# A change to a kernel

A Trainium2 kernel in raw Bass. Each change is traced through the code before it is run; then its result is given, and at the end why.

## The inputs

From the reference program:

~~~python
kernel_name = 'mk_flamingo_gated_d4_seqx_r8_1bf298'
~~~

The reference program's inputs, by name, type and shape:

~~~text
x: float32 [1, 1024, 128]
ctx_1024: float32 [1, 6404, 128]
mask_Bx1xS2_bf1: bool [1, 1, 6404]
g_xattn: float32 [4]
g_ffn: float32 [4]
L0_xattn_Wq: float32 [128, 128]
L0_xattn_bq: float32 [128]
L0_xattn_Wk: float32 [128, 128]
L0_xattn_bk: float32 [128]
L0_xattn_Wv: float32 [128, 128]
L0_xattn_bv: float32 [128]
L0_xattn_Wo: float32 [128, 128]
L0_xattn_bo: float32 [128]
L0_ffn_q_node_w: float32 [15, 128]
L0_ffn_q_node_b: float32 [15]
L0_ffn_q_w1: float32 [16, 128, 64]
L0_ffn_q_b1: float32 [16, 64]
L0_ffn_q_w2: float32 [16, 64, 128]
L0_ffn_q_b2: float32 [16, 128]
L0_ffn_k_node_w: float32 [15, 128]
L0_ffn_k_node_b: float32 [15]
L0_ffn_k_w1: float32 [16, 128, 64]
L0_ffn_k_b1: float32 [16, 64]
L0_ffn_k_w2: float32 [16, 64, 128]
L0_ffn_k_b2: float32 [16, 128]
L0_ffn_v_node_w: float32 [15, 128]
L0_ffn_v_node_b: float32 [15]
L0_ffn_v_w1: float32 [16, 128, 64]
L0_ffn_v_b1: float32 [16, 64]
L0_ffn_v_w2: float32 [16, 64, 128]
L0_ffn_v_b2: float32 [16, 128]
L1_xattn_Wq: float32 [128, 128]
L1_xattn_Wkv: float32 [128, 256]
L1_xattn_Wout: float32 [128, 128]
L1_xattn_bout: float32 [128]
L1_ffn_router_w: float32 [128, 14]
L1_ffn_rms_w: float32 [14, 128]
L1_ffn_w1: float32 [14, 128, 256]
L1_ffn_w2: float32 [14, 256, 128]
L1_ffn_rms_w_s: float32 [2, 128]
L1_ffn_w1_s: float32 [2, 128, 256]
L1_ffn_w2_s: float32 [2, 256, 128]
L2_xattn_Wq: float32 [128, 128]
L2_xattn_bq: float32 [128]
L2_xattn_Wk: float32 [128, 128]
L2_xattn_bk: float32 [128]
L2_xattn_Wv: float32 [128, 128]
L2_xattn_bv: float32 [128]
L2_xattn_ln_gamma: float32 [128]
L2_xattn_ln_beta: float32 [128]
L2_ffn_Wg: float32 [8, 128, 512]
L2_ffn_Wu: float32 [8, 128, 512]
L2_ffn_Wd: float32 [8, 512, 128]
L3_xattn_Wq: float32 [128, 128]
L3_xattn_bq: float32 [128]
L3_xattn_Wk: float32 [128, 128]
L3_xattn_bk: float32 [128]
L3_xattn_Wv: float32 [128, 128]
L3_xattn_bv: float32 [128]
L3_xattn_Wo: float32 [128, 128]
L3_xattn_bo: float32 [128]
L3_ffn_w_router: float32 [128, 8]
L3_ffn_wi: float32 [8, 128, 512]
L3_ffn_wo: float32 [8, 512, 128]
~~~

## The kernel

This version passes the check below. Parts that the changes do not touch are left out, as marked.

~~~python
from contextlib import ExitStack
import concourse.bass as bass
from concourse import mybir
F32 = mybir.dt.float32
BF16 = mybir.dt.bfloat16
F32R = mybir.dt.float32r
I32 = mybir.dt.int32
U8 = mybir.dt.uint8
ALU = mybir.AluOpType
ACT = mybir.ActivationFunctionType
X_AXIS = mybir.AxisListType.X
P = 128
S = 1024
D = 128
NT = S // P
CTX = 6404
H = 16
HD = D // H
NC = -(-CTX // P)
LAST = CTX - (NC - 1) * P
TC = 3
# ... lines 22 to 27 stand in the diff
PIECES = PARTS * HD
PROD = PARTS * PIECES
SROWS = PROD + 1 + PARTS
HALF = P // 2
T8 = H // 2
SCALE = float(HD) ** -0.5
# ... lines 34 to 36 left out
VC = HD + 1
ATT = ("L0", "L1", "L3")
NSW = 4
# ... lines 40 to 43 left out
        self.eng, self.sem, self.n = eng, sem, 0
    def __call__(self, ins):
        ins.then_inc(self.sem, 1)
        self.n = self.n + 1
        self.eng.wait_ge(self.sem, self.n)
# ... lines 49 to 62 stand in the diff
        for _qh in range(2):
            _nx = (NT // 2) * (_qh + 1) if ATT[_a] == "L1" else 0
            SWEEPS.append(Sweep(len(SWEEPS), _a, _hh, _qh, _nx, SWEEPS))
def flamingo_decoder(nc, t, out, ks, v_scr, q_scr, m_scr, row_scr):
    with ExitStack() as ctx:
        def sb(name, shape, dt=F32):
            return ctx.enter_context(nc.sbuf_tensor(name, shape, dt))
        def sem(name):
            return ctx.enter_context(nc.semaphore(name))
# ... lines 72 to 77 stand in the diff
        head_of = sb("head_of", [P, 32], BF16)
        stair = sb("stair", [P, P], BF16)
        upper = sb("upper", [P, P], BF16)
        ones_row = sb("ones_row", [1, P])
        zero_one = sb("zero_one", [P, 2, P])
# ... lines 83 to 90 left out
        wo = sb("wo", [P, 3, D])
# ... lines 92 to 105 left out
        kparts = sb("kparts", [P, PARTS, TC, 3, P], F32R)
        gram = sb("gram", [P, D + 1])
        sum_bk = sb("sum_bk", [P, D])
# ... lines 109 to 114 stand in the diff
        mask_f = sb("mask_f", [64, P])
        mask_fill = sb("mask_fill", [64, 2, P])
# ... lines 117 to 127 left out
        with nc.sbuf_tensor("q_parts", [P, PARTS, S], F32R) as q_parts:
            pass
        accs = sb("accs", [P, 4, S])
# ... lines 131 to 134 left out
        bound_row = sb("bound_row", [1, H])
        bound_max = sb("bound_max", [1, 1])
        flag = sb("flag", [1, 3], I32)
        with nc.sbuf_tensor("wide", [P, H, S], BF16) as wide:
# ... lines 139 to 147 stand in the diff
        kparts2 = [kparts[:, :, :, :, :], spare[:, 0:at_v].bitcast(F32R).rearrange("p (s c a k) -> p s c a k", s=PARTS, c=TC, a=3)]
        v_next2 = [v_next[:, :, :, :, :], spare[:, at_v:at_v + TC * 2 * H * VC].rearrange("p (c a h v) -> p c a h v", c=TC, a=2, h=H)]
        at_c = [TC * (D + 1) * i for i in range(UNROLL)]
        c_in = [c_in0[:, :, :]] + [spare2[:, o:o + TC * (D + 1)].rearrange("p (c d) -> p c d", c=TC) for o in at_c[:-1]]
        c_T = [c_T0[:, :], spare2[:, at_c[-1]:at_c[-1] + TW]]
        rden = sb("rden", [P, NT, H])
# ... lines 154 to 161 stand in the diff
        w_in = sem("w_in")
        wv_in = sem("wv_in")
        b_in = sem("b_in")
        w_late = sem("w_late")
        rows_in = sem("rows_in")
        rows_ready = sem("rows_ready")
        rows_out = sem("rows_out")
# ... lines 169 to 186 left out
        v_final = sem("v_final")
# ... lines 188 to 202 left out
        qn_ps = sem("qn_ps")
        bound_ready = sem("bound_ready")
# ... lines 205 to 211 stand in the diff
        acc_ev = sem("acc_ev")
# ... lines 213 to 217 left out
        mx_in = [sem(f"mx_in{a}") for a in range(3)]
# ... lines 219 to 223 left out
        mx_out = [sem(f"mx_out{a}") for a in range(3)]
# ... lines 225 to 228 left out
        def by_head(ap):
# ... lines 230 to 235 stand in the diff
            return qs[:, T8 // 2 * (u // 8) + u % 4, 512 * i:512 * i + 512]
        def norm_stats(chain, src):
            v = nc.vector
            for n in range(NT):
                last = v.bn_stats(ln_st[:, n, :], src[:, n, :])
# ... lines 241 to 245 left out
        def norm(dve, chain, src, dst, j, done=None, stats=True):
# ... lines 247 to 278 left out
        NODES, LEAVES, DEPTH = 15, 16, 4
        HC = LEAVES * 64 // P
# ... lines 281 to 284 left out
        probs_flat = probs[:, :, :, :].rearrange("p i e n -> p (i e n)")
# ... lines 286 to 289 left out
        B1_AT, RMS_AT = 3 * NODES, 3 * NODES + 3 * HC
# ... lines 291 to 299 stand in the diff
        qkv = [accs[:, n, :] for n in range(3)]
        v_tok = accs[:, 3, :]
        prob_q = [probs_flat[:, S * i:S * i + S] for i in range(2)]
        prob_T = [probs_flat[:, S * (2 + i):S * (3 + i)] for i in range(2)]
# ... lines 304 to 307 left out
        E1, E1S, HID1 = 14, 2, 256
        E2, E3, HID3, CAP = 8, 8, 512, 64
        rw1 = sb("rw1", [P, E1])
        rw3 = sb("rw3", [P, E3])
# ... lines 312 to 322 stand in the diff
        l2bq = sb("l2bq", [P, 1])
        gamma_b = sb("gamma_b", [P, 2, D])
        moe_acc = kf[:, :]
        moe_hid = [probs_flat, accs_flat]
# ... lines 327 to 404 left out
        def moe_sp(sp, m, parts, then=None):
# ... lines 406 to 458 left out
        def const_pool(g, chain):
# ... lines 460 to 465 left out
                         allow_small_or_imprecise_dtypes=True))
# ... lines 467 to 473 stand in the diff
        def between_pool(pool, a):
            if a == 1:
                m = MOE[0]
                pool.wait_ge(f_cols, 1)
                def scale(e, i, loads):
                    pool.wait_ge(e_in[i], loads)
                    nc.gpsimd.tensor_tensor(eA[i][:, 0:HID1], eA[i][:, 0:HID1],
                                             cols_w[:, bass.ds(e + RMS_AT, 1)].to_broadcast([P, HID1]), ALU.mult).then_inc(e_scaled, 1)
# ... lines 482 to 488 left out
                nc.gpsimd.tensor_tensor(flat, flat, mask_T[:, 0:NC].unsqueeze(2).to_broadcast([P, NC, H * VC]), ALU.mult).then_inc(v_final, 1)
        def moe_pe(pe, m, hT):
            te = nc.tensor
            def up(e, i, loads, first=False):
                pe.wait_ge(e_in[i], loads)
                if m.scaled:
                    pe.wait_ge(e_scaled, e + 1)
                for k in range(m.units):
                    c, half = divmod(k, 2)
# ... lines 498 to 506 left out
            def down(e, i, loads, first=False):
# ... lines 508 to 514 left out
                for n in range(NT):
                    for c in range(m.chunks):
                        last = te.matmul(PS[:, 6 + n // 4, n % 4 * P:n % 4 * P + P], moe_hid[i][:, S * c + P * n:S * c + P * n + P],
                                         eC[i][:, P * c:P * c + P], start=(c == 0 and (m.gated or (first and n % 4 == 0))), stop=True,
                                         skip_group_check=True)
# ... lines 520 to 545 left out
        def moe_dve(dve, m):
            v = nc.vector
            def mul(e, i):
                if not m.up:
                    return
                for k in range(m.units):
                    c, half = divmod(k, 2)
# ... lines 553 to 585 left out
        def router_dve(dve, chain, n_e, i):
# ... lines 587 to 599 left out
            for s, src in ((s1, pr), (s2, lg)):
# ... lines 601 to 605 left out
                if s is s1:
# ... lines 607 to 612 stand in the diff
            chain(v.tensor_tensor(b3, ps, node_b[:, :].unsqueeze(1).to_broadcast([P, NT, 3 * NODES]), ALU.add))
            chain(v.tensor_scalar(b3, b3, 0.0, None, ALU.is_ge))
            for l in range(DEPTH):
                w = 2 ** l
                dst = leaf[:, :, 0:LEAVES] if l == DEPTH - 1 else paths[l + 1][:, :, :]
                dst = dst.rearrange("p m (w s) -> p m w s", s=2)
# ... lines 619 to 653 left out
        def fff_act(act):
            sc = nc.scalar
# ... lines 656 to 659 left out
            for u in range(3 * 2 * HC):
# ... lines 661 to 664 left out
                col = B1_AT + HC * net + k // 2
# ... lines 666 to 829 left out
        def between_pe(pe, a):
# ... lines 831 to 856 left out
            if a == 2:
# ... lines 858 to 863 left out
                te.matmul(c2, ones[:, :], egate[:, :, 0:E3], start=True, stop=False)
                te.matmul(c2, tri[:, :], egate[:, :, E3:2 * E3], start=False, stop=True).then_inc(r_cum, 1)
                moe_pe(pe, MOE[2], xT)
        def xk_part(i, c):
# ... lines 868 to 874 stand in the diff
        MAX_OUT = 16 * (PARTS + 2) + KEYS_IN
        USES = [(NTILE + 1) // 2, NTILE // 2]
        STORES = 16 * PARTS * 2
# ... lines 878 to 886 left out
        def _(sp):
            ctx_rows = t["ctx_1024"][0]
            def load_ctx(j, off, n=TC):
                sp.dma_start(c_in[off % UNROLL][:, 0:n, 0:D],
                             ctx_rows[bass.ds(at(j, off, TW, 0), n * P), :].rearrange("(c p) d -> p c d", p=P)).then_inc(c_loaded[off % UNROLL], 16)
# ... lines 892 to 900 left out
            def k_step(j, off, ahead=TC):
                b = off % 2
                for c, done in enumerate((k_act, k_low)):
                    sp.wait_ge(done, at(j, off, 3, 3))
                    for e in range(2):
                        sp.dma_start(key_scr[bass.ds(at(j, off, TC, 0), TC), :, e, c].rearrange("c a d t k -> (d t) (c a) k"),
                                     kparts2[b][HALF * e:HALF * e + HALF, c].bitcast(F32).rearrange("p c a k -> p (c a) k")).then_inc(k_out[b], 16)
# ... lines 908 to 920 left out
            for a in range(3):
                def load_keys(b, c, hh, done):
                    for e in range(2):
                        parts = key_scr[bass.ds(c, 1), a, e, :, :, hh * (T8 // 2):(hh + 1) * (T8 // 2), :].rearrange("c s d t k -> (c s d) (t k)")
                        sp.dma_start(kr[b][HALF * e:HALF * e + PROD, :, :].bitcast(F32).rearrange("r t k -> r (t k)"),
# ... lines 926 to 936 stand in the diff
                        sp.wait_ge(k_low, 3 * NTILE + i + 1)
                        for c in range(PARTS):
# ... lines 939 to 961 stand in the diff
                    sp.wait_ge(mx_out[a], 16 * PARTS)
# ... lines 963 to 969 stand in the diff
                    if s.w % NSW == 0 and ATT[a] == "L1":
# ... lines 971 to 989 stand in the diff
                between_sp(sp, a, load_values)
# ... lines 991 to 994 left out
        def _(pool):
# ... lines 996 to 1028 left out
            g.memset(zero_one[:, 1, :], 1.0)
            chain(g.memset(valid[:, :], 1.0))
            chain(g.affine_select(out=valid[:, :], in_=valid[:, :], compare_op=ALU.is_ge, fill=0.0,
                                  base=CTX - 1, pattern=[[-1, P]], channel_multiplier=-P))
# ... lines 1033 to 1039 stand in the diff
                chain(g.memset(one_row[HALF * e + PROD:HALF * e + PROD + 1, :], 1.0))
            for c in range(PARTS):
                for r in range(PARTS):
                    at_r = PIECES * c + HD * r
                    dst = pick[:, c].rearrange("p t (e x) -> p t e x", e=2)[:, :, :, at_r:at_r + HD]
# ... lines 1045 to 1053 left out
            for a in range(3):
                pool.wait_ge(v_final, a + 1)
                if ATT[a] == "L1":
                    pool.wait_ge(xv_ready, 1)
# ... lines 1058 to 1075 stand in the diff
            sc = nc.scalar
            chain = Chain(act, act_c)
            for a in (0, 2):
                for i, n in ((1, "bk"), (0, "bq")):
                    src = t[f"{ATT[a]}_xattn_{n}"].rearrange("(t e d o) -> e d t o", t=T8, e=2, o=1)
                    for e in range(2):
                        act.dma_start(bqk[HALF * e:HALF * e + HALF, i, a:a + 1], src[e], allow_slow_non_contiguous=True).then_inc(b_in, 16)
            for i, n in ((0, "L0_xattn_bv"), (2, "L3_xattn_bv"), (3, "L2_xattn_bk"), (4, "L2_xattn_bv")):
                act.dma_start(b5[:, i, :], t[n].partition_broadcast(P)).then_inc(b_in, 16)
            def k_step(j, off, first=False, last=False):
                b = off % 2
                buffer_out(act, k_out, STORES, j, off)
                for a in range(3):
# ... lines 1089 to 1093 left out
                    sc.activation(ksq[:, a, :], PS[:, 1 + a, 0:TW], ACT.Square, bias=bqk[:, 1, a:a + 1]).then_inc(k_act, 1)
                    if a == 0 and not last:
                        rows(j, off + 1, first)
            def rows(j, off, first=False):
# ... lines 1098 to 1100 left out
                sc.activation(c_T[off % 2], PS[:, 0, 0:TW], ACT.Copy).then_inc(ct_ready, 1)
# ... lines 1102 to 1108 left out
            act.dma_start(mask_u8[NC - 1:NC, 0:LAST], mask[(NC - 1) * P:CTX].unsqueeze(0)).then_inc(rows_in, 16)
            act.dma_start(c_last[0:LAST, 0:D], t["ctx_1024"][0][(NC - 1) * P:CTX, :]).then_inc(rows_in, 16)
            act.dma_start(x[:, :, :], t["x"][0].rearrange("(n p) d -> p n d", p=P)).then_inc(x_in, 16)
# ... lines 1112 to 1118 stand in the diff
                for i, n in enumerate(("g_xattn", "g_ffn")):
                    act.dma_start(gates_raw[:, 4 * i:4 * i + 4], t[n].partition_broadcast(P)).then_inc(w_late, 16)
            def constant_rows():
# ... lines 1122 to 1127 stand in the diff
                for i in range(2):
                    act.dma_start(rows_of[i, 0:NC], mask_fill[0:NC, i, :].unsqueeze(1).to_broadcast([NC, T8 // 2, P])).then_inc(rows_out, 16)
            with act.Fori(0, ROUNDS) as j:
# ... lines 1131 to 1140 left out
            for a in range(3):
                ln_act(act, 2 * a + (a == 2) * 2)
                if ATT[a] == "L1":
                    for i in range(2):
                        act.wait_ge(k_ps, 3 * NTILE + i + 1)
# ... lines 1146 to 1150 left out
                        sc.activation(ksq[:, :, :].rearrange("p a k -> p (a k)")[:, cols], PS[:, 4 + i, :], ACT.Square).then_inc(k_act, 1)
                for i in range(2):
# ... lines 1153 to 1155 left out
                    sc.activation(qsq[:, cols], PS[:, 2 + i, :], ACT.Square, bias=bqk[:, 0, a:a + 1]).then_inc(q_act, 1)
                for u in range(0, QU, 2):
                    act.wait_ge(qc_ps, QU * a + u + 1)
                    sc.activation(q_rows(u), PS[:, u % 4, :], ACT.Identity, bias=one_row[:, 0:1]).then_inc(qc_act, 1)
                if a == 0:
# ... lines 1161 to 1180 stand in the diff
        @block.tensor
        def _(pe):
            te = nc.tensor
            pe.wait_ge(ident_ready, 1)
            def rows(j, off, last=False):
# ... lines 1186 to 1190 left out
                for c in range(TC):
                    src = c_last[:, 0:D] if last and c == TC - 1 else c_in[b][:, c, 0:D]
# ... lines 1193 to 1201 left out
            def k_step(j, off, first=False, last=False, before_last=False):
# ... lines 1203 to 1219 left out
                for c in range(TC):
                    src = c_last[:, :] if last and c == TC - 1 else c_in[off % UNROLL][:, c, :]
# ... lines 1222 to 1237 left out
            for a in range(3):
# ... lines 1239 to 1272 left out
                if a == 0:
# ... lines 1274 to 1280 left out
                    te.transpose(PS[:, 1, 0:96], rows_w[0:96, :], ident[0:96, 0:96]).then_inc(f_cols_ps, 1)
# ... lines 1282 to 1284 left out
                    pe.wait_ge(kn_ev, NTILE)
# ... lines 1286 to 1293 left out
                with pe.If(need_max > 0):
                    def max_scores(c, hh, q0, first=False, xc=None):
                        pe.wait_ge(mx_in[a], KEYS_IN * c + (KEYS_IN * (q0 // 4) + KEYS_IN))
                        for r in range(4):
                            if not (first and hh == 0 and r < 2):
                                pe.wait_ge(mx_red[a], 4 * c + (q0 + r - 1))
                            for e in range(2):
                                for n in range(0 if xc is None else xc, NT):
# ... lines 1302 to 1308 stand in the diff
                    nx = NT if a == 1 else 0
                    for hh in range(2):
                        q0 = 4 * hh * (NC + nx)
                        max_scores(0, hh, q0, first=True)
                        with pe.Fori(1, NC) as c:
                            max_scores(c, hh, q0)
                        for xc in range(nx):
                            max_scores(NC + xc, hh, q0, xc=xc)
                    pe.wait_ge(mx_red[a], 8 * (NC + nx))
                    pe.wait_ge(mx_run[a], 8 * (NC + nx) - 8)
# ... lines 1319 to 1384 stand in the diff
                    last = te.transpose(PS[:, n // 4, n % 4 * P:n % 4 * P + P], att[:, n, :], ident[:, :])
# ... lines 1386 to 1394 left out
        def _(dve):
# ... lines 1396 to 1403 left out
            def k_step(j, off, first=False):
                b = off % 2
                buffer_out(dve, v_out, 16, j, off)
                for c in range(TC):
                    dve.wait_ge(v_ps, at(j, off, TC, c + 1))
                    bank = 4 + (off + c) % 2
# ... lines 1410 to 1443 left out
            for a in range(3):
# ... lines 1445 to 1502 left out
                with dve.If(need_max > 0):
                    def reduce_scores(c, hh, q0, first=False, xc=0):
                        for r in range(4):
# ... lines 1506 to 1509 left out
                            if first:
                                v.reduce_max(run, ps, X_AXIS).then_inc(mx_red[a], 1)
                                dve.wait_ge(mx_red[a], 4 * c + (q0 + r + 1))
                            else:
                                v.reduce_max(new, ps, X_AXIS).then_inc(mx_red[a], 1)
                                dve.wait_ge(mx_red[a], 4 * c + (q0 + r + 1))
                                v.tensor_tensor(run, run, new, ALU.max).then_inc(mx_run[a], 1)
                                dve.wait_ge(mx_run[a], 4 * c + (q0 - 4 * hh - 3 + r))
                    nx = NT if a == 1 else 0
                    for hh in range(2):
                        q0 = 4 * hh * (NC + nx)
# ... lines 1521 to 1527 left out
                    v.tensor_scalar(mneg[:, :], PS[:, 0, 0:P], -1.0, None, ALU.mult).then_inc(mx_run[a], 1)
                    dve.wait_ge(mx_run[a], n0 + 1)
                    v.tensor_copy(mparts[:, 0, :], mneg[:, :]).then_inc(mx_run[a], 1)
                    dve.wait_ge(mx_run[a], n0 + 2)
# ... lines 1532 to 1542 stand in the diff
                add_to_x(dve, (0, 1, 3)[a], PS[:, 2:4, :].rearrange("p b n -> p (b n)"), y_ps, a + 1, k)
# ... lines 1544 to 1557 left out
    v_scr = nc.dram_tensor("values", (P, NC, 2, H * VC), F32, kind="Internal").ap()
# ... lines 1559 to 1564 left out
~~~

## The check

Each version is built for the chip and then run in the instruction-level simulator with its race detector on. The run must end, and the outputs must be finite and agree with the reference within bounds. A version can fail by a data race, a semaphore race, a deadlock, NaN or inf, wrong values, a read of memory that it has not written, or a refusal by the build. The simulator fills memory that was never written with NaN and refuses most reads of bytes that still belong to an earlier tile.

## Change 1, to the kernel above

~~~diff
--- before.py
+++ after.py
@@ -22,6 +22,10 @@
 NTILE = NC // TC
 TW = TC * P
 UNROLL = 4
+FULL = NC - 1
+BODY = 2 * TC
+ROUNDS_S = FULL // TC
+RING = 6
 SPLIT = 3
 KROWS = SPLIT * HD
 PARTS = 2
@@ -49,14 +53,16 @@
 class Sweep:
     def __init__(self, w, a, hh, qh, nx, before):
         self.w, self.a, self.hh, self.qh, self.nx = w, a, hh, qh, nx
-        self.n = NC + nx
+        self.n = FULL + nx
         self.chunks = sum(s.n for s in before)
-        self.pairs = 4 * self.chunks
-        self.groups = 2 * self.chunks
-        self.ring = [sum(-(-(s.n - b) // TC) for s in before) for b in range(TC)]
-        self.aligned = all(s.n % TC == 0 for s in before[-1:])
+        self.quads = 2 * self.chunks
+        self.groups = 4 * self.chunks
+    def buf(self, c):
+        return (self.chunks + c) % TC
+    def uses(self, c):
+        return (self.chunks + c) // TC
     def seen(self, c):
-        return max(0, P * (c - NC - 4 * self.qh))
+        return max(0, P * (c - FULL - 4 * self.qh))
 SWEEPS = []
 for _a in range(len(ATT)):
     for _hh in range(2):
@@ -72,6 +78,7 @@
         PS = ctx.enter_context(nc.psum_tensor("PS", [P, 8, 512], F32))
         key_scr = nc.dram_tensor("key_pieces", (NC + NT, 3, 2, PARTS, HD, T8, P), F32, kind="Internal").ap()
         max_scr = nc.dram_tensor("maximum_pieces", (PARTS, P, P), F32, kind="Internal").ap()
+        wo_scr = nc.dram_tensor("output_rows", (3, P, D), F32, kind="Internal").ap()
         strip_scr = nc.dram_tensor("mask_strips", (2, NC + NT, T8 // 2 * P), F32, kind="Internal").ap()
         ident = sb("ident", [P, P])
         ident_b = sb("ident_b", [P, P], BF16)
@@ -109,6 +116,8 @@
         n_bv = sb("n_bv", [1, D])
         gram_v = sb("gram_v", [P, D])
         vs = sb("vs", [P, NC + NT, H, VC])
+        with nc.sbuf_tensor("p_left", [P, 512], F32) as p_left:
+            pass
         v_next = sb("v_next", [P, TC, 2, H, VC])
         kmax = sb("kmax", [P, NTILE + 2])
         mask_u8 = sb("mask_u8", [64, P], U8)
@@ -139,9 +148,11 @@
             pass
         qs = sb("qs", [P, T8, S], F32R)
         kr = [sb(f"kr{b}", [P, T8 // 2, P], F32R) for b in range(TC)]
-        vr = [sb(f"vr{b}", [P, H // 2, 32]) for b in range(TC)]
-        probs = sb("probs", [P, 4, 2, 512])
-        prob = [probs[:, i] for i in range(4)]
+        vr = [sb(f"vr{b}", [P, 32 * (H // 2) + 16]) for b in range(TC)]
+        k_left = sb("k_left", [P, T8 * P + P + 32], F32R)
+        v_left = sb("v_left", [P, 2, P])
+        probs = sb("probs", [P, RING, 2, 512])
+        prob = [probs[:, i] for i in range(RING)]
         spare = probs[:, :, :, :].rearrange("p i e n -> p (i e n)")
         spare2 = accs[:, :, :].rearrange("p g n -> p (g n)")
         at_v = PARTS * 3 * TW
@@ -154,8 +165,8 @@
         att, att_T = xn, xT
         run_max = sb("run_max", [P, H, NT])
         new_max = sb("new_max", [P, 2 * NT])
-        mneg = sb("mneg", [P, P])
-        mparts = sb("mparts", [P, PARTS, P], F32R)
+        mneg = spare[:, 0:P]
+        mparts = spare[:, P:P + PARTS * P].bitcast(F32R).rearrange("p (c k) -> p c k", c=PARTS)
         ident_ready = sem("ident_ready")
         first_const = sem("first_const")
         const_ready = sem("const_ready")
@@ -205,7 +216,12 @@
         bound_in = sem("bound_in")
         flag_ready = sem("flag_ready")
         kr_in = [sem(f"kr_in{b}") for b in range(TC)]
+        left_in = sem("left_in")
+        wo_out = sem("wo_out")
         v_copied = sem("v_copied")
+        left_ready = sem("left_ready")
+        left_done = sem("left_done")
+        left_used = sem("left_used")
         s_ready = sem("s_ready")
         p_ready = sem("p_ready")
         pv_done = sem("pv_done")
@@ -230,6 +246,9 @@
             return ap.rearrange("p (t e d) -> p e d t", t=T8, e=2)
         def edt(ap):
             return ap.rearrange("p (e d t) -> p e d t", e=2, d=HD)
+        def left_blocks(rows, e, hh):
+            start = T8 // 2 * P * hh + LAST * e
+            return rows[:, start:start + T8 // 2 * (P + 32)].rearrange("r (t x) -> r t x", x=P + 32)[:, :, 0:LAST]
         QU = 2 * T8
         def q_rows(u):
             i = u // 4 % 2
@@ -291,9 +310,15 @@
         node_b = sb("node_b", [P, 3 * NODES])
         leaf_b2 = sb("leaf_b2", [96, 3, D])
         leaf_sel = sb("leaf_sel", [96, HC, P], BF16)
-        bits = sb("bits", [P, NT * 3, NODES])
-        paths = [None] + [sb(f"path{l}", [P, NT * 3, 2 ** l]) for l in range(1, DEPTH)]
-        leaf = sb("leaf", [P, NT * 3, 32])
+        used = 4096
+        def scratch(shape):
+            nonlocal used
+            n = shape[0] * shape[1]
+            used += n
+            return probs_flat[:, used - n:used].rearrange("p (a b) -> p a b", b=shape[1])
+        bits = scratch([NT * 3, NODES])
+        paths = [None] + [scratch([NT * 3, 2 ** l]) for l in range(1, DEPTH)]
+        leaf = scratch([NT * 3, 32])
         leaf_T = wide32[0:96, 6 * S:7 * S]
         leaf_Tb = wide32[0:96, 7 * S:7 * S + S // 2].bitcast(BF16)
         hid = [probs_flat[:, 512 * r:512 * r + 512] for r in range(4)]
@@ -312,11 +337,7 @@
         countdown = sb("countdown", [P, LEAVES])
         tri = sb("tri", [P, P])
         ones = sb("ones", [P, P])
-        logit = sb("logit", [P, NT, E1])
-        rprob = sb("rprob", [P, NT, E1])
-        work = sb("work", [P, NT, E1])
-        sel1 = sb("sel1", [P, NT, E1])
-        sel2 = sb("sel2", [P, NT, E1])
+        logit, rprob, work, sel1, sel2 = (scratch([NT, E1]) for _ in range(5))
         egate = sb("egate", [P, NT, E1 + E1S])
         rmax = sb("rmax", [P, NT])
         rsum = sb("rsum", [P, NT])
@@ -467,7 +488,6 @@
             chain(g.memset(ones[:, :], 1.0))
             chain(g.affine_select(out=tri[:, :], in_=ones[:, :], compare_op=ALU.is_ge, fill=0.0,
                                   base=0, pattern=[[1, P]], channel_multiplier=-1))
-            g.memset(leaf[:, :, :], 0.0)
             g.memset(rows_w[:, :], 0.0)
             g.memset(leaf_b2[:, :, :], 0.0)
             chain(g.memset(egate[:, :, E1:E1 + E1S], 1.0))
@@ -607,6 +627,7 @@
                     chain(v.scalar_tensor_tensor(lg, s1, -2.0, pr, ALU.mult, ALU.add))
         def fff_dve(dve, chain):
             v = nc.vector
+            v.memset(leaf[:, :, :], 0.0)
             dve.wait_ge(f_node, 1)
             ps = PS[:, 2, 0:NT * 3 * NODES].rearrange("p (n m) -> p n m", n=NT)
             b3 = bits[:, :, :].rearrange("p (n m) k -> p n (m k)", n=NT)
@@ -868,7 +889,8 @@
             return kparts[:, c].rearrange("p c a k -> p (c a k)")[:, 512 * i:512 * i + 512]
         def at(j, off, per, add):
             return off * per + add if j is None else j * (UNROLL * per) + (off * per + add)
-        ROWS_OUT = 16 * (2 * TC + 1 + 2)
+        ROWS_OUT = 16 * (2 * TC + 4 + 1 + 2)
+        LEFT_IN = 16 * (8 + 4 + 16)
         KEYS_IN = 16 * 3
         BIASES_IN = 16 * (8 + 4)
         ROWS_IN = 16 * 3
@@ -926,11 +948,30 @@
                                      parts.unsqueeze(0).to_broadcast([PARTS, PIECES, T8 // 2 * P])).then_inc(done, 16)
                     row = strip_scr[a // 2, bass.ds(c, 1), :].to_broadcast([2, T8 // 2 * P])
                     sp.dma_start(kr[b][PROD:PROD + HALF + 1:HALF, :, :].bitcast(F32).rearrange("r t k -> r (t k)"), row).then_inc(done, 16)
+                def load_left(hh):
+                    for e in range(2):
+                        for r in range(PARTS):
+                            rows = slice(HALF * e + PIECES * r, HALF * e + PIECES * r + PIECES)
+                            src = key_scr[NC - 1, a, e, :, :, T8 // 2 * hh:T8 // 2 * hh + T8 // 2, 0:LAST].rearrange("s d t k -> (s d) t k")
+                            sp.dma_start(left_blocks(k_left[rows, :].bitcast(F32), e, hh), src).then_inc(left_in, 16)
+                        src = strip_scr[a // 2, NC - 1:NC, :].rearrange("c (t k) -> c t k", k=P)[:, :, 0:LAST]
+                        sp.dma_start(left_blocks(k_left[HALF * e + PROD:HALF * e + PROD + 1, :].bitcast(F32), e, hh), src).then_inc(left_in, 16)
+                def load_left_values():
+                    for head in range(H):
+                        hh, h = divmod(head, H // 2)
+                        row = 32 * (h // 2) + LAST * (h % 2)
+                        col = 32 * (h % 4) + 16 * (h // 4)
+                        sp.dma_start(v_left[row:row + LAST, hh, col:col + VC], vs[0:LAST, NC - 1, head, :]).then_inc(left_in, 16)
+                first = SWEEPS[4 * a]
                 for b in range(2):
                     sp.wait_ge(k_out[b], KEYS_OUT[b] + (STORES if a > 1 else 0))
                 sp.wait_ge(rows_out, ROWS_OUT)
                 for c in range(TC):
-                    load_keys(c, c, 0, kr_in[c])
+                    load_keys(first.buf(c), c, 0, kr_in[first.buf(c)])
+                if a:
+                    sp.wait_ge(left_used, NSW * a)
+                for hh in range(2):
+                    load_left(hh)
                 if ATT[a] == "L1":
                     for i in range(2):
                         sp.wait_ge(k_act, 3 * NTILE + i + 1)
@@ -939,23 +980,26 @@
                             for e in range(2):
                                 sp.dma_start(key_scr[NC + 4 * i:NC + 4 * i + 4, 1, e, c].rearrange("c d t k -> (d t) c k"),
                                              xk_part(i, c)[HALF * e:HALF * e + HALF, :].bitcast(F32).rearrange("p (c k) -> p c k", c=4)).then_inc(k_out[i], 16)
+                sp.wait_ge(v_final, a + 1)
+                load_left_values()
                 sp.wait_ge(bound_ready, a + 1)
                 sp.dma_start(bound_row[0:1, :], bound[32 * a:32 * a + H, 0:1]).then_inc(bound_in, 16)
                 sp.wait_ge(flag_ready, a + 1)
                 need_max = sp.value_load(flag[0:1, a:a + 1], min_val=0, max_val=1)
                 with sp.If(need_max > 0):
-                    sp.wait_ge(kr_in[0], KEYS_IN * (SWEEPS[4 * a].ring[0] + 1))
+                    home = first.buf(0)
+                    sp.wait_ge(kr_in[home], KEYS_IN * (first.uses(0) + 1))
                     for hh in range(2):
                         q0 = 4 * hh * (NC + (NT if a == 1 else 0))
                         if hh:
                             sp.wait_ge(mx_ps[a], q0)
-                        load_keys(0, 0, hh, mx_in[a])
+                        load_keys(home, 0, hh, mx_in[a])
                         with sp.Fori(1, NC) as c:
                             sp.wait_ge(mx_ps[a], q0 + 4 * c)
-                            load_keys(0, c, hh, mx_in[a])
+                            load_keys(home, c, hh, mx_in[a])
                         for c in range(NC, NC + (NT if a == 1 else 0)):
                             sp.wait_ge(mx_ps[a], q0 + 4 * c)
-                            load_keys(0, c, hh, mx_in[a])
+                            load_keys(home, c, hh, mx_in[a])
                     sp.wait_ge(mx_dve[a], 1)
                     for c in range(PARTS):
                         sp.dma_start(max_scr[c], mparts[:, c, :].bitcast(F32)).then_inc(mx_out[a], 16)
@@ -963,7 +1007,7 @@
                     for e in range(2):
                         src = max_scr.rearrange("c (t e n) k -> e c t (n k)", t=T8, e=2)[e]
                         sp.dma_start(qs[HALF * e + PROD + 1:HALF * e + SROWS, :, :].bitcast(F32), src).then_inc(mx_out[a], 16)
-                    load_keys(0, 0, 0, mx_out[a])
+                    load_keys(home, 0, 0, mx_out[a])
                     sp.wait_ge(mx_out[a], MAX_OUT)
                 sp.end_ifs()
                 for s in SWEEPS[4 * a:4 * a + 4]:
@@ -971,19 +1015,21 @@
                         for b in range(2):
                             sp.wait_ge(k_out[b], KEYS_OUT[b] + STORES)
                     for c in range(TC if s.w % NSW else 0):
-                        sp.wait_ge(s_ready, s.pairs + (4 * c - 8 if s.aligned else 0))
-                        load_keys(c, c, s.hh, kr_in[c])
-                    with sp.Fori(1, NTILE) as i:
-                        for b in range(TC):
-                            sp.wait_ge(s_ready, i * (4 * TC) + (s.pairs + 4 * b - 8))
-                            load_keys(b, i * TC + b, s.hh, kr_in[b])
-                    for c in range(NC, s.n):
-                        sp.wait_ge(s_ready, s.pairs + 4 * c - 8)
-                        load_keys(c % TC, c, s.hh, kr_in[c % TC])
+                        sp.wait_ge(s_ready, s.groups + 4 * (c - TC) + 4)
+                        load_keys(s.buf(c), c, s.hh, kr_in[s.buf(c)])
+                    with sp.Fori(1, ROUNDS_S) as i:
+                        for c in range(TC):
+                            sp.wait_ge(s_ready, i * (2 * BODY) + (s.groups + 4 * (c - TC) + 4))
+                            load_keys(s.buf(c), i * TC + c, s.hh, kr_in[s.buf(c)])
+                    for c in range(ROUNDS_S * TC, s.n):
+                        sp.wait_ge(s_ready, s.groups + 4 * (c - TC) + 4)
+                        load_keys(s.buf(c), c if c < FULL else c + 1, s.hh, kr_in[s.buf(c)])
                 end = SWEEPS[4 * a + 3]
-                sp.wait_ge(s_ready, end.pairs + 4 * end.n)
+                sp.wait_ge(s_ready, end.groups + 4 * end.n)
+                sp.wait_ge(left_ready, NSW * (a + 1))
                 def load_values():
                     sp.wait_ge(v_copied, end.chunks + end.n)
+                    sp.wait_ge(left_in, LEFT_IN * (a + 1))
                     for b in range(2):
                         sp.wait_ge(v_out[b], 16 * USES[b])
                     sp.dma_start(vs[:, 0:NC, :, :].rearrange("p c h v -> p c (h v)"), v_scr[:, :, a, :]).then_inc(v_in, 16)
@@ -1033,7 +1079,9 @@
             chain(g.memset(valid_last[:, :], 0.0))
             chain(g.memset(valid_last[0:LAST, :], 1.0))
             for b in range(TC):
-                g.memset(vr[b][:, :, :], 0.0)
+                g.memset(vr[b][:, :], 0.0)
+            g.memset(k_left[:, :].bitcast(F32), 0.0)
+            g.memset(v_left[:, :, :], 0.0)
             g.memset(one_row[:, :], 0.0)
             chain(g.memset(pick[:, :, :, :].bitcast(F32), 0.0))
             for e in range(2):
@@ -1058,18 +1106,19 @@
                 for s in SWEEPS[4 * a:4 * a + 4]:
                     h0 = s.hh * (H // 2)
                     def copy_values(b, c):
-                        g.tensor_copy(vr[b][:, :, 0:VC], vs[:, bass.ds(c, 1), h0:h0 + H // 2, :].rearrange("p o h v -> p (o h) v")).then_inc(v_copied, 1)
+                        dst = vr[b][:, 0:32 * (H // 2)].rearrange("p (h w) -> p h w", w=32)[:, :, 16:16 + VC]
+                        g.tensor_copy(dst, vs[:, bass.ds(c, 1), h0:h0 + H // 2, :].rearrange("p o h v -> p (o h) v")).then_inc(v_copied, 1)
                     for c in range(TC):
                         if s.w:
-                            pool.wait_ge(pv_done, s.groups + (2 * c - 4 if s.aligned else 0))
-                        copy_values(c, c)
-                    with pool.Fori(1, NTILE) as i:
-                        for b in range(TC):
-                            pool.wait_ge(pv_done, i * (2 * TC) + (s.groups + 2 * b - 4))
-                            copy_values(b, i * TC + b)
-                    for c in range(NC, s.n):
-                        pool.wait_ge(pv_done, s.groups + 2 * c - 4)
-                        copy_values(c % TC, c)
+                            pool.wait_ge(pv_done, s.quads + 2 * (c - TC) + 2)
+                        copy_values(s.buf(c), c)
+                    with pool.Fori(1, ROUNDS_S) as i:
+                        for c in range(TC):
+                            pool.wait_ge(pv_done, i * BODY + (s.quads + 2 * (c - TC) + 2))
+                            copy_values(s.buf(c), i * TC + c)
+                    for c in range(ROUNDS_S * TC, s.n):
+                        pool.wait_ge(pv_done, s.quads + 2 * (c - TC) + 2)
+                        copy_values(s.buf(c), c if c < FULL else c + 1)
                 between_pool(pool, a)
         @block.scalar
         def _(act):
@@ -1112,7 +1161,11 @@
             def attention_weights():
                 for a, l in enumerate(ATT):
                     act.dma_start(wq_in[:, a, :], t[f"{l}_xattn_Wq"][:, :]).then_inc(w_late, 16)
-                    act.dma_start(wo[:, a, :], t["L1_xattn_Wout" if a == 1 else f"{l}_xattn_Wo"][:, :]).then_inc(w_late, 16)
+                    w_o = t["L1_xattn_Wout" if a == 1 else f"{l}_xattn_Wo"]
+                    for hh in range(2):
+                        half = slice(HALF * hh, HALF * hh + HALF)
+                        act.dma_start(wo_scr[a, half, :].rearrange("(j g d) o -> g j (d o)", j=4, g=2),
+                                      w_o[half, :].rearrange("(g j d) o -> g j (d o)", j=4, g=2)).then_inc(wo_out, 16)
                     act.dma_start(bo[0:1, a, :], t["L1_xattn_bout" if a == 1 else f"{l}_xattn_bo"].unsqueeze(0)).then_inc(w_late, 16)
                 for i, n in enumerate(("L2_xattn_Wk", "L2_xattn_Wv", "L2_xattn_Wq")):
                     act.dma_start(l2w[:, i, :], t[n][:, :]).then_inc(w_late, 16)
@@ -1122,6 +1175,14 @@
                 for b in range(TC):
                     for e in range(2):
                         act.dma_start(kr[b][HALF * e + PROD + 1:HALF * e + SROWS, :, :].bitcast(F32), zero_one[0:PARTS * T8 // 2, 1, :]).then_inc(rows_out, 16)
+                for e in range(2):
+                    for hh in range(2):
+                        own = k_left[HALF * e + PROD + 1:HALF * e + SROWS, :].bitcast(F32)
+                        ones = zero_one[0:PARTS, 1, 0:16].rearrange("r (t k) -> r t k", k=LAST)
+                        act.dma_start(left_blocks(own, e, hh), ones).then_inc(rows_out, 16)
+                act.wait_ge(wo_out, 16 * 6)
+                for a in range(3):
+                    act.dma_start(wo[:, a, :], wo_scr[a]).then_inc(w_late, 16)
                 rows_of = strip_scr.rearrange("i c (t k) -> i c t k", k=P)
                 act.dma_start(rows_of[0, NC:NC + NT], zero_one[0:NT, 0, :].unsqueeze(1).to_broadcast([NT, T8 // 2, P])).then_inc(rows_out, 16)
                 act.wait_ge(rows_ready, 1)
@@ -1161,20 +1222,33 @@
                     act.wait_ge(w_late, WEIGHTS_LATE)
                     sc.activation(gates[:, :], gates_raw[:, :], ACT.Tanh).then_inc(wprep_ready, 1)
                 for s in SWEEPS[4 * a:4 * a + 4]:
-                    def exps(b, c, first=False, q0=0):
+                    prev = SWEEPS[s.w - 1] if s.w % NSW else None
+                    def exps(c, p, i=0, q0=0):
+                        n = s.groups + 4 * c + p
+                        act.wait_ge(s_ready, i * (2 * BODY) + (n + 1))
+                        if n >= RING:
+                            act.wait_ge(pv_done, i * BODY + ((n - RING) // 2 + 1))
+                        bank = 2 * (n % TC)
+                        sc.activation(prob[n % RING][:, :, q0:], PS[:, bank:bank + 2, q0:], ACT.Exp, scale=SCALE).then_inc(p_ready, 1)
+                    def exps_left(s):
+                        act.wait_ge(left_ready, s.w + 1)
+                        if s.w:
+                            act.wait_ge(left_used, s.w)
+                        sc.activation(p_left[:, :], PS[:, 6, :], ACT.Exp, scale=SCALE).then_inc(left_done, 1)
+                    for c in range(TC):
                         for p in range(4):
-                            act.wait_ge(s_ready, 4 * c + (s.pairs + p + 1))
-                            if not (first and s.w == 0 and c < 1):
-                                act.wait_ge(pv_done, 2 * c + (s.groups + p // 2 - 1))
-                            slot = (b + p) % 3
-                            sc.activation(prob[p][:, :, q0:], PS[:, 2 * slot:2 * slot + 2, q0:], ACT.Exp, scale=SCALE).then_inc(p_ready, 1)
-                    for c in range(TC):
-                        exps(c, c, True)
-                    with act.Fori(1, NTILE) as i:
-                        for b in range(TC):
-                            exps(b, i * TC + b)
-                    for c in range(NC, s.n):
-                        exps(c % TC, c, q0=s.seen(c))
+                            exps(c, p)
+                            if prev and (c, p) == (0, 1):
+                                exps_left(prev)
+                    with act.Fori(1, ROUNDS_S) as i:
+                        for c in range(TC):
+                            for p in range(4):
+                                exps(c, p, i)
+                    for c in range(ROUNDS_S * TC, s.n):
+                        for p in range(4):
+                            exps(c, p, q0=s.seen(c))
+                    if s.w % NSW == NSW - 1:
+                        exps_left(s)
                 act.wait_ge(atT_ps, a + 1)
                 sc.activation(att_T[:, :], PS[:, 0:2, :].rearrange("p b n -> p (b n)"), ACT.Copy).then_inc(atT_ready, 1)
                 between_act(act, a)
@@ -1302,7 +1376,7 @@
                                     o = PS[:, 4 * (r % 2) + 2 * e + n // 4, n % 4 * P:n % 4 * P + P]
                                     diag = xc == n
                                     own = slice(HALF * e, HALF * e + SROWS)
-                                    last = te.matmul(o, qs[own, T8 // 2 * hh + r, n * P:n * P + P], kr[0][own, r, :], start=True, stop=not diag)
+                                    last = te.matmul(o, qs[own, T8 // 2 * hh + r, n * P:n * P + P], kr[SWEEPS[4 * a].buf(0)][own, r, :], start=True, stop=not diag)
                                     if diag:
                                         last = te.matmul(o, ident_b[:, :], upper[:, :], start=False, stop=True)
                             last.then_inc(mx_ps[a], 1)
@@ -1319,66 +1393,80 @@
                     te.transpose(PS[:, 0, 0:P], run_max[:, :, :].rearrange("p h n -> p (h n)"), ident[:, :]).then_inc(mx_tp[a], 1)
                     pe.wait_ge(mx_out[a], MAX_OUT)
                 pe.end_ifs()
+                def left_scores(s):
+                    if s.w % NSW == 0:
+                        pe.wait_ge(left_in, LEFT_IN * (a + 1))
+                    if s.w:
+                        pe.wait_ge(left_done, s.w)
+                    for tt in range(T8 // 2):
+                        t8 = T8 // 2 * s.hh + tt
+                        last = te.matmul(PS[:, 6, :], k_left[:, P * t8:P * t8 + P], qs[:, t8, 512 * s.qh:512 * s.qh + 512], start=(tt == 0), stop=(tt == T8 // 2 - 1))
+                    last.then_inc(left_ready, 1)
+                def left_values(s):
+                    pe.wait_ge(left_done, s.w + 1)
+                    te.matmul(PS[:, 7, :], v_left[:, s.hh, :], p_left[:, :], start=False, stop=True, skip_group_check=True).then_inc(left_used, 1)
+                def values(s, c, g, i=0):
+                    q0 = s.seen(c)
+                    n = s.groups + 4 * c + 2 * g
+                    pe.wait_ge(p_ready, i * (2 * BODY) + (n + 2))
+                    if g == 0:
+                        pe.wait_ge(v_copied, i * TC + (s.chunks + c + 1))
+                    fresh = isinstance(i, int) and c == 0 and g == 0
+                    if fresh and s.w:
+                        pe.wait_ge(acc_ev, s.w)
+                    for j in range(4):
+                        at_v = 32 * (4 * g + j) + 16 - 16 * g
+                        last = te.matmul(PS[32 * j:32 * j + 32, 7, q0:], vr[s.buf(c)][:, at_v:at_v + 32], prob[(n + j // 2) % RING][:, j % 2, q0:],
+                                         start=fresh, stop=True, skip_group_check=True)
+                    last.then_inc(pv_done, 1)
                 for s in SWEEPS[4 * a:4 * a + 4]:
-                    if s.w:
-                        pe.wait_ge(p_ready, s.pairs)
-                    def scores(b, c, j, loads, first=False, xc=None):
-                        if j == 0:
-                            pe.wait_ge(kr_in[b], loads)
-                        if not (first and 4 * c + j < 3):
-                            pe.wait_ge(p_ready, 4 * c + (s.pairs + j - 2))
-                        for e in range(2):
-                            own = slice(HALF * e, HALF * e + SROWS)
-                            q0 = 0 if xc is None else s.seen(NC + xc)
-                            o = PS[:, 2 * ((b + j) % 3) + e, q0:]
-                            late = xc is not None and xc >= 4 * s.qh
-                            last = te.matmul(o, kr[b][own, j, :], qs[own, T8 // 2 * s.hh + j, 512 * s.qh + q0:512 * s.qh + 512], start=True, stop=not late)
-                            if late:
-                                last = te.matmul(o[:, 0:P], ident_b[:, :], stair[:, :], start=False, stop=True)
-                        last.then_inc(s_ready, 1)
-                    def values(b, c, g, first=False, q0=0):
+                    prev = SWEEPS[s.w - 1] if s.w % NSW else None
+                    def scores(c, g, i=0):
+                        b, q0 = s.buf(c), s.seen(c)
+                        late = c >= FULL + 4 * s.qh
                         if g == 0:
-                            pe.wait_ge(v_copied, c + (s.chunks + 1))
-                        pe.wait_ge(p_ready, 4 * c + (s.pairs + 2 * g + 2))
-                        if first and c == 0 and s.w:
-                            pe.wait_ge(acc_ev, s.w)
-                        for j in range(4):
-                            last = te.matmul(PS[32 * j:32 * j + 32, 6 + g, q0:], vr[b][:, 4 * g + j, :], prob[2 * g + j // 2][:, j % 2, q0:],
-                                             start=(first and c == 0), stop=True, skip_group_check=True)
-                        last.then_inc(pv_done, 1)
-                    for c in range(TC):
-                        ld = KEYS_IN * (s.ring[c] + 1)
-                        scores(c, c, 0, ld, True)
-                        scores(c, c, 1, ld, True)
-                        if c:
-                            values(c - 1, c - 1, 1, True)
-                        scores(c, c, 2, ld, True)
-                        scores(c, c, 3, ld, True)
-                        values(c, c, 0, True)
-                    with pe.Fori(1, NTILE) as i:
-                        for b in range(TC):
-                            c = i * TC + b
-                            ld = i * KEYS_IN + KEYS_IN * (s.ring[b] + 1)
-                            scores(b, c, 0, ld)
-                            scores(b, c, 1, ld)
-                            values((b - 1) % TC, i * TC + (b - 1), 1)
-                            scores(b, c, 2, ld)
-                            scores(b, c, 3, ld)
-                            values(b, c, 0)
-                    for c in range(NC, s.n):
-                        b = c % TC
-                        ld = KEYS_IN * (s.ring[b] + c // TC + 1)
-                        scores(b, c, 0, ld, xc=c - NC)
-                        scores(b, c, 1, ld, xc=c - NC)
-                        values((b - 1) % TC, c - 1, 1, q0=s.seen(c - 1))
-                        scores(b, c, 2, ld, xc=c - NC)
-                        scores(b, c, 3, ld, xc=c - NC)
-                        values(b, c, 0, q0=s.seen(c))
-                    values((s.n - 1) % TC, s.n - 1, 1, q0=s.seen(s.n - 1))
+                            pe.wait_ge(kr_in[b], i * KEYS_IN + KEYS_IN * (s.uses(c) + 1))
+                        for p in (2 * g, 2 * g + 1):
+                            n = s.groups + 4 * c + p
+                            if n >= TC:
+                                pe.wait_ge(p_ready, i * (2 * BODY) + (n - TC + 1))
+                            for e in range(2):
+                                own = slice(HALF * e, HALF * e + SROWS)
+                                o = PS[:, 2 * (n % TC) + e, q0:]
+                                last = te.matmul(o, kr[b][own, p, :], qs[own, T8 // 2 * s.hh + p, 512 * s.qh + q0:512 * s.qh + 512], start=True, stop=not late)
+                                if late:
+                                    last = te.matmul(o[:, 0:P], ident_b[:, :], stair[:, :], start=False, stop=True)
+                            last.then_inc(s_ready, 1)
+                    scores(0, 0)
+                    if prev:
+                        values(prev, prev.n - 1, 0)
+                        left_scores(prev)
+                    scores(0, 1)
+                    if prev:
+                        values(prev, prev.n - 1, 1)
+                        left_values(prev)
+                    for c in range(1, TC):
+                        for g in range(2):
+                            scores(c, g)
+                            values(s, c - 1, g)
+                    with pe.Fori(1, ROUNDS_S) as i:
+                        for c in range(TC):
+                            for g in range(2):
+                                scores(c, g, i)
+                                values(s, c - 1, g, i)
+                    for c in range(ROUNDS_S * TC, s.n):
+                        for g in range(2):
+                            scores(c, g)
+                            values(s, c - 1, g)
+                    if s.w % NSW == NSW - 1:
+                        left_scores(s)
+                        for g in range(2):
+                            values(s, s.n - 1, g)
+                        left_values(s)
                 pe.wait_ge(acc_ev, NSW * (a + 1))
                 for n in range(NT):
-                    for g in range(4):
-                        last = te.transpose(PS[:, n, g * P:(g + 1) * P], accs[:, g, n * P:(n + 1) * P], ident[:, :])
+                    for hh in range(2):
+                        last = te.transpose(PS[:, n, hh * P:(hh + 1) * P], accs[:, hh, n * P:(n + 1) * P], ident[:, :])
                     last.then_inc(at_ps, 1)
                 for n in range(NT):
                     pe.wait_ge(at_rd, NT * a + max(n + 1, 2))
@@ -1532,11 +1620,11 @@
                     v.tensor_tensor(mparts[:, 1, :], mneg[:, :], mparts[:, 0, :], ALU.subtract).then_inc(mx_dve[a], 1)
                 dve.end_ifs()
                 for s in SWEEPS[4 * a:4 * a + 4]:
-                    dve.wait_ge(pv_done, s.groups + 2 * s.n)
-                    v.tensor_copy(accs[:, 2 * s.hh:2 * s.hh + 2, 512 * s.qh:512 * s.qh + 512], PS[:, 6:8, :]).then_inc(acc_ev, 1)
+                    dve.wait_ge(left_used, s.w + 1)
+                    v.tensor_copy(accs[:, s.hh, 512 * s.qh:512 * s.qh + 512], PS[:, 7, :]).then_inc(acc_ev, 1)
                 for n in range(NT):
                     dve.wait_ge(at_ps, NT * a + n + 1)
-                    heads = PS[:, n, :].rearrange("p (h w) -> p h w", w=32)
+                    heads = PS[:, n, 0:2 * P].rearrange("p (h w) -> p h w", w=16)
                     chain(v.reciprocal(rden[:, n, :].unsqueeze(2), heads[:, :, HD:VC]))
                     v.tensor_tensor(att[:, n, :].rearrange("p (h d) -> p h d", h=H), heads[:, :, 0:HD],
                                     rden[:, n, :].unsqueeze(2).to_broadcast([P, H, HD]), ALU.mult).then_inc(at_rd, 1)
~~~

### Trace

1. The diff, hunk by hunk.
- Constants: FULL=50, BODY=6, ROUNDS_S=16, RING=6. Sweep gains buf, uses and quads (2 per chunk), and groups becomes 4 per chunk.
- DRAM: wo_scr. SBUF: p_left over v_next, wider vr, k_left, v_left, probs of 6 slots, mneg and mparts moved into probs.
- Semaphores: left_in, wo_out, left_ready, left_done, left_used. left_blocks is added.
- bits, paths, leaf and the router scratch move into probs_flat from 4096; the leaf memset moves to DVE.
- ROWS_OUT and LEFT_IN counts; SP load_left, load_left_values and new key-ring waits.
- Pool: memsets and the copy ring. ACT: wo permutation through DRAM, ones rows, exps, exps_left.
- PE: max scores read the home buffer; left_scores, left_values, values, scores with PV in bank 7; transposes of two halves.
- DVE: one accumulator copy per sweep and 16-wide heads.

2. Counts. load_left issues, per hh, 2 halves × (2+1) = 6 DMAs, so 12 in all; the values add 16. LEFT_IN = 16*28 agrees. rows_out: 6 + 4 + 1 + 2 = 13, equal to `2 * TC + 4 + 1 + 2`. w_late keeps its total, with three wo loads moved. These agree.

3. Does left_blocks stay in bounds and land correctly? Start = 512*hh + 4*e, length 640, at most 516+640 = 1156 of 1184 columns. Pair t sits at 160t, which is block t, column 32t+4e. Output rows of left_scores are therefore 32t+4e+k. v_left's row is `32 * (h // 2) + LAST * (h % 2)`, the same. Other rows give exp(0)=1 times a zero in v_left. left_scores reads all 128 rows of qs, and `sc.activation(q_rows(u), PS[:, u % 4, :], ...)` for even u and VectorE for odd u write all of them. No NaN arises there.

4. PV layout. vr holds head h at 32h+16..32h+24. For g=0, at_v=32h+16 puts values at rows 32j+0..8; for g=1, at_v=32h puts them at 32j+16..24. v_left's column `32 * (h % 4) + 16 * (h // 4)` matches. Start is set only at c=0, g=0, once for each quadrant of bank 7; g=1 then adds. The Trainium skill's PSUM page has first_mm clear bank × written quadrants, so four column tiles do not clear each other. att comes out in (j g d) order, and wo_scr is written in "(j g d)" from "(g j d)", so the projection agrees.

5. Scratch size: bits 360, paths 48+96+192=336, leaf 768, router 5*112=560, total 2024 of the 2048 floats above 4096. moe_hid with four chunks ends at 4096. The space fits.

6. Key ring on SP. Global chunk G uses buffer G%3, use G//3. The load of chunk c waits `s.groups + 4 * (c - TC) + 4`, which is all four pairs of chunk c-3; the loop adds 12 per trip. PE waits KEYS_IN*(uses+1+i). Pool waits `quads + 2*(c-TC) + 2`, both groups of chunk c-3. Tail chunks 48 and 49 are static, and c>=50 maps to c+1. All consistent.

7. Does p_left over v_next race with the last store of v_next? Tile 16 uses buffer 0. No line printed here waits on v_out[0] for that store before ACT's first exps_left; the call order of attention_weights and constant_rows, and the wait that places the k_left memset before ACT's ones, are in left-out lines. These stay open.

8. ACT ring of probs. `if n >= RING:` tests a Python n that leaves out the loop variable. In sweep 0 groups=0, so inside Fori the pairs n=0..5 have no pv_done wait on any trip. Is slot reuse still ordered? PE order is scores(C,0), values(C-1,0), scores(C,1), values(C-1,1). Before scores(C,0), values(C-2,1) has covered pairs up to 4C-5; ACT overwrites 4C-6 and 4C-5. Before scores(C,1), values(C-1,0) covers 4C-4 and 4C-3, exactly those overwritten. The TensorE page says matmuls start and complete in program order, so the s_ready wait carries it. This one survives.

9. The PE guard has the same shape:
`if n >= TC: pe.wait_ge(p_ready, i * (2 * BODY) + (n - TC + 1))`
In sweep 0, groups=0, so within `pe.Fori(1, ROUNDS_S)` c=0 gives n=0,1,2 for p=0,1,2. The test is false when the loop body is emitted, so no wait exists there on any of the 15 trips. Real pair numbers are 12i, 12i+1, 12i+2.

10. First trip, i=1. Pair 12 writes banks 2*(0%3)=0 and 1. The previous occupant is pair 9, banks 2*(9%3)=0 and 1, read by ACT's ninth-index exp, whose completion is p_ready=10. Which waits has PE passed by then? Static scores(2,1), p=3: n=11, wait p_ready>=9. values(s,1,1): n=6, wait p_ready>=8. The kr_in[0] wait covers a load released by s_ready>=4. So only p_ready>=9 is established, and exp of pair 9 may be reading, or not yet started.

11. Could a later wait close it? values(s,-1,0,i) waits 12 + (-4) + 2 = 10, but comes after pairs 12 and 13 are written. Pair 13 (banks 2, 3) needs exp 10, p_ready>=11, also absent. Pair 14 (banks 4, 5) needs exp 11, p_ready>=12, with only 10 known. Pair 15 has n=3 and waits 12+1=13, after those writes. v_copied is released by pv_done and says nothing of pairs 9 to 11.

12. Middle trip i=8: pair 96 needs p_ready>=94; the last passed wait is scores of pair 95, 96+(11-2)=... with i=7 it is 84+9=93. One short again. Last trip i=15 repeats it: 178 needed, 177 held. Later sweeps have groups>=200 and carry the wait. The replaced code waited on every loop trip, since its skip was keyed to `first`.

13. Consequence: TensorE writes PSUM banks 0/1 with nothing ordering it after ScalarE's read of pair 9. The PSUM page names such same-bank, same-quadrant access a collision. Exps are the slower stream, 1024 columns per partition each, so PE is likely to be ahead and overwrite scores in use. Values could go wrong too, but the race is met at the access itself.

14. Weighing: layouts, counts and rings agree; the left-out waits of step 7 are only possible faults. The missing p_ready waits in sweep 0's PE loop hold on every schedule and come in the first attention. The forecast is a data race on PSUM between PE scores and ACT exps.

Verdict before the run: it fails with a data race (chance of passing: 5 in 100).

### Result

The version failed with a data race.

~~~text
PsumBankConflict: PSUM bank conflict (core 0): PE WRITE(PS) and the earlier Activation READ(PS) both use PSUM bank 0, partitions 0-31, and nothing orders them: the earlier instruction is Activation instruction #213 and engine PE is only synchronized with Activation instructions through #212.
Prior Instruction I-3404 : ACT Activation wait:S[pv_done]>=2 out=[dt.float32@probs_set+3072:[[6144, 128], [1, 1024]]] in=[dt.float32@PS_set:[[4096, 128], [1, 1024]], 0, 0.3535533905932738, 0] func=ActivationFunctionType.Exp  update:S[p_ready]++1
Current Instruction I-6767 :  PE Matmult wait:S[kr_in0]>=R[PE_tmp_6764] out=[dt.float32@PS_set:[[4096, 128], [1, 512]]] in=[dt.float32r@qs_set:[[8192, 35], [1, 512]], dt.float32r@kr0_set:[[512, 35], [1, 128]]] start_tensor_calc=True stop_tensor_calc=True tile_size=(64, 128) tile_position=(0, 0) 
~~~

## Trying a fix

Steps 9 and 10 found it: Activation #213 is the exp of pair 9 (probs offset 3072, slot 3; PSUM banks 0 and 1), and PE is synchronized through #212, pair 8. Loop trips need both guards, `n >= TC` and step 8's `n >= RING`, always true.

~~~diff
--- before.py
+++ after.py
@@ -1227,5 +1227,5 @@
                         n = s.groups + 4 * c + p
                         act.wait_ge(s_ready, i * (2 * BODY) + (n + 1))
-                        if n >= RING:
+                        if n >= RING or not isinstance(i, int):
                             act.wait_ge(pv_done, i * BODY + ((n - RING) // 2 + 1))
                         bank = 2 * (n % TC)
@@ -1429,5 +1429,5 @@
                         for p in (2 * g, 2 * g + 1):
                             n = s.groups + 4 * c + p
-                            if n >= TC:
+                            if n >= TC or not isinstance(i, int):
                                 pe.wait_ge(p_ready, i * (2 * BODY) + (n - TC + 1))
                             for e in range(2):
~~~

On trip 1 pairs 12, 13 and 14 now wait for p_ready 10, 11 and 12, the exps of pairs 9, 10 and 11. ACT's added wait at pair 12 is pv_done 4, released by `values(s, 1, 1)`, which precedes those scores, so no cycle arises. Later sweeps keep their waits. The remaining risk is a fault the first stop hid, in the left-chunk buffers or the scratch moved into probs; their printed counts and orders agree. Chance of passing: 82 in 100.

The patched version passed the check.

The run confirms that the p_ready waits end the bank conflict and that no further fault met the check; the patched version was not run on a chip. The patch cures the fault and takes nothing back from the change. "need both guards" is too strong: only the PE wait is needed, since step 8's order already covers the slots of probs. The PE hunk was not run alone, so this rests on that order. No other printed place shows the slip.

## Why change 1 failed

The deciding rule is on the Trainium skill's PSUM page: accesses of two engines to one bank and quadrant must be ordered. Before the change, `if not (first and 4 * c + j < 3):` left the wait out only where `first` was set, so every loop trip kept it. By that page a chip raises `PSUM_COLLISION` when the accesses coincide, and readers mostly get wrong data. Scores overwritten before the exp reads them would also be wrong.

The trace in hindsight. The trace's forecast was right, and steps 9 and 10 decided it.

Step 11's "v_copied is released by pv_done" does not hold on trip 1: the count of 3 awaited there is the copy of chunk 2 in sweep 0, for which `if s.w:` leaves the `pv_done` wait out. Its conclusion stands, since that copy awaits no exp.

Step 12 is false in one expression: "96+(11-2)=..." would be 105. The wait for pair 95 is 7 * 12 + 9 = 93, the value that the step then uses.

Step 8 found the same omission in ACT's `if n >= RING:` and argued that PE order covers the slots. Recounted, that holds: the values call that frees two slots precedes, in PE order, the scores whose `s_ready` counts ACT awaits before it refills them.

Step 13's "Exps are the slower stream" rests on no timing, and the race does not depend on it.

Step 7 rested in part on left-out lines. The patched version keeps those lines, and the check found no race in them.

To carry over. When a ring's waits are emitted in a hardware loop under a Python guard meant to skip the first uses, check whether the guarded number includes the loop register. If it does not, work out the first trip in real slot numbers against what the waits already passed and the engine's own order establish.
